# A change to a kernel

A Trainium2 kernel in Tile. Each change is traced through the code before it is run; then its result is given, and at the end why.

## The inputs

From the reference program:

~~~python
kernel_name = 'mk_gnn_preln_d2_gnn_r8_21e7b8'
~~~

The reference program's inputs, by name, type and shape:

~~~text
x: float32 [12500, 256]
src: int32 [200000]
dst: int32 [200000]
edge_weight: float32 [200000]
edge_weight1: float32 [200000, 1]
L0_gnn_weight: float32 [256, 256]
L1_gnn_Wq: float32 [256, 256]
L1_gnn_bq: float32 [256]
L1_gnn_Wk: float32 [256, 256]
L1_gnn_bk: float32 [256]
L1_gnn_Wv: float32 [256, 256]
L1_gnn_bv: float32 [256]
L1_gnn_Wo: float32 [256, 256]
L1_gnn_bo: float32 [256]
~~~

## The kernel

This version passes the check below. Parts that the changes do not touch are left out, as marked.

~~~python
import math
from contextlib import ExitStack
import concourse.bass as bass
from concourse import mybir
from concourse.masks import make_identity
F32 = mybir.dt.float32
I32 = mybir.dt.int32
U8 = mybir.dt.uint8
I16 = mybir.dt.int16
ALU = mybir.AluOpType
AF = mybir.ActivationFunctionType
AX = mybir.AxisListType
PSUM = bass.MemoryType.PSUM
DRAM = bass.MemoryType.DRAM
N, E, D, H, DH = 12500, 200000, 256, 8, 32
P = 128
G = 512
W = G // P
NG = (E + G - 1) // G
NBLK = (NG + P - 1) // P
TAIL = E - (NG - 1) * G
NPT = 3
NS = NPT * P
NB = 8
# ... lines 25 to 27 left out
PRE0 = 4
HC = 4
BIAS = 49152
SB = 4
SMT = ((-1, 0), (1, 1), (1, 2), (2, 2), (3, 0), (3, 0), (3, 2), (3, 2), (3, 2), (4, 0))
NQ = (N + P - 1) // P
# ... lines 34 to 47 left out
HR, CT = 38, 3
NHT = 4 * HR
GS = [(P - HR) * 4 // CT, P, P]
NGS = sum(GS)
# ... lines 52 to 58 stand in the diff
SCALE = float(DH) ** -0.5
def blk(g):
    return g // P, g % P
def sblk(g):
    b = 0
    while g >= GS[b]:
        g -= GS[b]
# ... lines 66 to 70 left out
class Gnn:
    def __init__(self, tc, ins, out):
        self.tc, self.nc, self.i, self.out = tc, tc.nc, ins, out
    def consts(self, cp):
# ... lines 75 to 77 left out
        it = cp.tile([P, P], I32, name="it")
# ... lines 79 to 81 left out
        ic = cp.tile([P, 1], I32, name="ic")
# ... lines 83 to 88 left out
        nc.vector.tensor_scalar(self.trash, self.pcol, float(N), None, op0=ALU.add)
# ... lines 90 to 94 left out
        nc.vector.tensor_reduce(self.selg, self.ident[:nb, :nb].rearrange("p (g h) -> p g h", h=H), op=ALU.add, axis=AX.X)
        nc.vector.tensor_reduce(self.selh, self.ident[:nb, :nb].rearrange("p (g h) -> p h g", h=H), op=ALU.add, axis=AX.X)
# ... lines 97 to 99 left out
    def sort_consts(self, it, ic):
        nc, kp = self.nc, self.k0
        ev = kp.tile([P, 1], I32, name="ev")
        nc.vector.tensor_scalar(ev, ic, 1, None, op0=ALU.bitwise_and)
        self.sgn = kp.tile([P, 1], F32, name="sgn")
        nc.vector.tensor_scalar(self.sgn, ev, -2.0, 1.0, op0=ALU.mult, op1=ALU.add)
        gr = kp.tile([P, P], I32, name="gr")
        nc.vector.tensor_scalar(gr, it, 1, None, op0=ALU.logical_shift_right)
        nc.vector.tensor_tensor(gr, gr, it, op=ALU.bitwise_xor)
        self.turn = kp.tile([P, 7, P], F32, name="turn")
        for j in range(7):
# ... lines 111 to 117 stand in the diff
        if b < NBLK - 1:
            nc.sync.dma_start(t, v[b * P * G:(b + 1) * P * G].rearrange("(p e) -> p e", e=G))
            return
        r = NG - 1 - b * P
# ... lines 122 to 125 left out
        if pad:
            nc.sync.dma_start(t[r:r + 1, TAIL:, None],
                              bass.AP(tensor=v.tensor, offset=v.offset + E - 1, ap=[[1, 1], [0, G - TAIL], [1, 1]]))
    def cols(self, rows, ng, outs):
        nc = self.nc
        pc = self.tp.tile([P, G], F32, name="tps", bufs=2).rearrange("p (w e) -> p w e", e=P)
        for w in range(W):
            nc.tensor.transpose(pc[:, w, :ng], rows[:ng, w * P:(w + 1) * P], self.ident[:ng, :ng])
        for o in outs:
            nc.scalar.copy(o[:, :ng, :].rearrange("p g w -> p w g"), pc[:, :, :ng])
    def prep_a(self, b):
        nc, cp, wp = self.nc, self.kp, self.wp
        ng = min(P, NG - b * P)
        si = wp.tile([P, G], I32, name="si", bufs=1)
        self.load_group_rows(si, self.i["src"], b, True)
        di = wp.tile([P, G], I32, name="di", bufs=1)
        self.load_group_rows(di, self.i["dst"], b, True)
        ei = wp.tile([P, G], F32, name="W")
        self.load_group_rows(ei, self.i["edge_weight"], b, False)
        if b < NPT:
            ki = wp.tile([P, G], I32, name="ki", bufs=1)
            nc.vector.tensor_scalar(ki, si, float(BIAS), None, op0=ALU.add)
            if b == 0:
                nc.vector.tensor_scalar(ki[:HR], ki[:HR], float(HBIAS - BIAS), None, op0=ALU.add)
# ... lines 150 to 155 left out
    def prep_c(self, b):
        nc, cp, wp = self.nc, self.kp, self.wp
# ... lines 158 to 165 left out
        nc.vector.tensor_scalar(gb[:, 3:4], df[:, 0:1], 1.0, None, op0=ALU.add)
        for j, c, o in ((4, PACE * (1 + 1e-5), -OL - 1), (5, PACE * (1 - 1e-5), OU)):
            v = gb[:, j:j + 1]
            nc.vector.tensor_scalar(v, self.pcol, c, c * (b * P + o), op0=ALU.mult, op1=ALU.add)
            nc.vector.tensor_scalar(v, v, 0.0, None, op0=ALU.max)
            nc.vector.tensor_scalar(v, v, v, None, op0=ALU.mult)
        nc.vector.tensor_scalar(gb[:, 0:1], df[:, 0:1], gb[:, 4:5], float(N - P), op0=ALU.max, op1=ALU.min)
        nc.vector.tensor_scalar(gb[:, 6:7], df[:, 0:1], gb[:, 4:5], gb[:, 5:6], op0=ALU.max, op1=ALU.min)
        gi = cp.tile([P, 7], I32, name=f"gi{b}")
# ... lines 175 to 185 left out
        l0 = self.l0r = self.k0.tile([P, G], F32, name="l0r")
# ... lines 187 to 191 left out
    def sort(self, b):
        nc, wp, tp = self.nc, self.wp, self.tp
# ... lines 194 to 196 left out
        def stage(d, flip=False, kp=None, vp=None, rows=False):
# ... lines 198 to 213 left out
            m = wp.tile([P, G // 2], I32, name="m").rearrange("p (n m) -> p n m", m=e)
# ... lines 215 to 225 left out
        def turned(t, apart=False):
# ... lines 227 to 230 left out
        for k in range(1, 10):
            stage(1 << (k - 1), True)
            yield
            for j in range(k - 2, -1, -1):
                stage(1 << j)
                yield
        for k in range(10, 17):
            own = b == 0 and k == 16
            kt, vt = turned(K, own), turned(V, own)
            K = wp.tile([P, G], F32, name="K")
            nc.vector.tensor_tensor(K.rearrange("p (w e) -> p w e", e=P), kt.rearrange("p (w e) -> p w e", e=P),
                                    self.turn[:, k - 10][:, None, :].to_broadcast([P, W, P]), op=ALU.mult)
            V = wp.tile([P, G], F32, name="W")
            nc.scalar.copy(V, vt)
            for j in range(k - 10, -1, -1):
                stage(1 << j, vp=vt if j == k - 10 else None, rows=True)
                yield
            if own:
                for d in (P, 2 * P):
                    stage(d, rows=True)
                    yield
            if k == 16:
                break
            kt, vt = turned(K), turned(V)
            K = wp.tile([P, G], F32, name="K")
            nc.scalar.copy(K, kt)
            V = wp.tile([P, G], F32, name="W")
            nc.scalar.copy(V, vt)
            stage(G // 2, kp=kt, vp=vt)
            yield
            for j in range(7, -1, -1):
                stage(1 << j)
                yield
        k0 = self.k0
        dT = k0.tile([P, G], I32, name=f"dT{b}")
        ki = K.bitcast(I32)
        nc.vector.tensor_scalar(dT, ki, (1 << 14) - 1, None, op0=ALU.bitwise_and)
        sp = wp.tile([P, G], I32, name="sp", bufs=1)
        nc.vector.tensor_scalar(sp, ki, 14, None, op0=ALU.logical_shift_right)
        sf = wp.tile([P, G], F32, name="spf", bufs=1)
        nc.vector.tensor_copy(sf, sp)
# ... lines 272 to 277 stand in the diff
        nc.scalar.copy(eT, V)
        yield
        rows = turned(sf)
        bc = wp.tile([P, 1], F32, name="bc", bufs=1)
        nc.vector.tensor_reduce(bc, rows, op=ALU.min, axis=AX.X)
        nc.vector.memset(bc[0:1], float(BIAS))
        gs = k0.tile([P, 1], I32, name=f"gs{b}")
        far = None
        if b == 1:
            far = k0.tile([P, 4], F32, name="far")
            nc.vector.tensor_scalar(far[:, 0:1], self.pcol, BPACE, float(BIAS - BM), op0=ALU.mult, op1=ALU.add)
            nc.vector.tensor_scalar(far[:, 1:2], far[:, 0:1], 2.0 * BM, None, op0=ALU.add)
            nc.vector.tensor_scalar(far[:, 2:3], bc, far[:, 0:1], far[:, 1:2], op0=ALU.max, op1=ALU.min)
            nc.vector.tensor_tensor(far[:, 3:4], far[:, 2:3], bc, op=ALU.not_equal)
            bc = far[:, 2:3]
        nc.vector.tensor_scalar(gs, bc, -float(BIAS), None, op0=ALU.add)
# ... lines 294 to 300 left out
        yield
# ... lines 302 to 304 left out
        fm = wp.tile([P, 4], F32, name="fm", bufs=1)
        nc.vector.tensor_reduce(fm[:, 0:1], cs, op=ALU.max, axis=AX.X)
        nc.vector.tensor_scalar(cs, cs, self.pcol, None, op0=ALU.is_equal)
        nc.vector.tensor_reduce(fm[:, 1:2], sT, op=ALU.max, axis=AX.X)
        nc.vector.tensor_scalar(fm[:, 2:3], bs[:, P - 1:], float(N - P + BIAS), None, op0=ALU.is_lt)
        nc.vector.tensor_scalar(fm[:, 3:4], fm[:, 1:2], float(P - 1), None, op0=ALU.is_gt)
        nc.vector.tensor_scalar(fm[:, 0:1], fm[:, 0:1], float(P), None, op0=ALU.is_gt)
        nc.vector.tensor_tensor(fm[:, 2:3], fm[:, 2:3], fm[:, 3:4], op=ALU.max)
        if far is not None:
            nc.vector.tensor_tensor(fm[:, 2:3], fm[:, 2:3], far[:, 3:4], op=ALU.max)
        nc.vector.tensor_tensor(self.fl[:, b, 0:1], fm[:, 0:1], fm[:, 2:3], op=ALU.max)
        self.part[b] = dT, eT, sT, gs, cs
# ... lines 317 to 320 left out
    def paced(self, B, at, n, first, pace, bias, margin):
        nc = self.nc
        lo = self.wp.tile([P, G], F32, name="pf", bufs=1)
        for j in range(0, n, P):
            m = min(P, n - j)
            nc.vector.tensor_scalar(lo[:, j:j + m], self.iof[:, :m], pace, bias - margin + pace * j, op0=ALU.mult, op1=ALU.add)
        nc.vector.tensor_tensor(B, at, lo[:, :n], op=ALU.max)
        nc.vector.tensor_scalar(lo[:, :n], lo[:, :n], 2.0 * margin, None, op0=ALU.add)
        nc.vector.tensor_tensor(B, B, lo[:, :n], op=ALU.min)
        nc.vector.tensor_tensor(lo[:, :n], B, at, op=ALU.not_equal)
        nc.vector.tensor_reduce(self.fm[:, first:first + 1], lo[:, :n], op=ALU.max, axis=AX.X)
        nc.vector.tensor_scalar(self.fm[:, first + 1:first + 2], B[:, n - 1:n], float(N - P + bias), None, op0=ALU.is_lt)
    def tile_bases(self, dT, sf, eT, turned):
        nc, k0, wp, tp = self.nc, self.k0, self.wp, self.tp
        rows = turned(sf)
        bc = wp.tile([P, W], F32, name="bc4", bufs=1)
        nc.vector.tensor_reduce(bc, rows.rearrange("p (w e) -> p w e", e=P), op=ALU.min, axis=AX.X)
        br = tp.tile([P, G], F32, name="tps", bufs=2)
        for w in range(W):
            nc.tensor.transpose(br[:, w * P:(w + 1) * P], bc[:, w:w + 1].to_broadcast([P, P]), self.ident)
        sT = k0.tile([P, G], F32, name="sT0")
        nc.scalar.copy(self.in_order(sT), self.by_col(sf))
# ... lines 343 to 348 stand in the diff
        self.paced(B, bs[:, NHT:].rearrange("p (j i) -> p j i", i=CT)[:, :, 0], n, 0, CPACE, BIAS, CM)
        gs = k0.tile([1, n], I32, name="gs0")
        nc.vector.tensor_scalar(gs, B[0:1], -float(BIAS), None, op0=ALU.add)
        st = sT[:, NHT:].rearrange("p (j i) -> p j i", i=CT)
        nc.vector.tensor_tensor(st, st, B[:, :, None].to_broadcast([P, n, CT]), op=ALU.subtract)
        cs = k0.tile([P, n], F32, name="cs0")
        self.part[0] = dT, eT, sT, gs, cs
        yield
        nc.vector.memset(cs[:, 0:1], -1.0)
        nc.vector.tensor_sub(cs[:, 1:], B[:, 1:], B[:, :n - 1])
        nc.vector.tensor_reduce(self.fm[:, 2:3], cs, op=ALU.max, axis=AX.X)
        nc.vector.tensor_scalar(cs, cs, self.pcol, None, op0=ALU.is_equal)
        self.hb = bs
    def hot_prep(self):
# ... lines 363 to 368 stand in the diff
        self.gh = k0.tile([1, n], I32, name="gh")
        nc.vector.tensor_scalar(self.gh, B[0:1], -float(HBIAS), None, op0=ALU.add)
        nc.vector.tensor_tensor(sT[:, :n], sT[:, :n], B, op=ALU.subtract)
        nc.vector.tensor_reduce(fm[:, 6:7], sT, op=ALU.max, axis=AX.X)
        mv = self.mv = self.cew.rearrange("p g w -> p (g w)")[:, :n]
        nc.vector.tensor_sub(bs[:, 1:n], B[:, 1:], B[:, :n - 1])
        nc.vector.tensor_reduce(fm[:, 5:6], bs[:, 1:n], op=ALU.max, axis=AX.X)
        nc.vector.tensor_tensor(mv[:, 1:], sT[:, :n - 1], bs[:, 1:n], op=ALU.is_equal)
        nc.vector.tensor_tensor(mv[:, 1:], mv[:, 1:], eT[:, :n - 1], op=ALU.mult)
        nd = self.nd = self.csf.rearrange("p g w -> p (g w)")[:, P + P // 2:P + P // 2 + n]
        nc.vector.tensor_scalar(self.in_order(nd), self.by_col(dT)[:, :, :, :HR], -1.0, None, op0=ALU.mult)
        nc.vector.tensor_reduce(fm[:, 7:8], nd, op=ALU.min, axis=AX.X)
        nc.vector.tensor_scalar(fm[:, 7:8], fm[:, 7:8], -1.0, None, op0=ALU.mult)
# ... lines 382 to 388 stand in the diff
        if i == 0:
            self.hx[c] = self.wp.tile([P, HC, D], F32, name="xh", bufs=3)
        v = self.hv[j] = nc.sync.value_load(self.gh[0:1, j:j + 1], min_val=max(0, int(HPACE * j - HM) - 1),
                                            max_val=min(N - 1, int(HPACE * j + HM) + 2))
        nc.sync.dma_start(self.hx[c][:, i], self.A[1][bass.ds(v, P), :])
    def hot_ones(self, j):
        nc = self.nc
        _, eT, sT, _, _ = self.part[0]
        h = self.ho[j] = self.wp.tile([P, D], F32, name="h", bufs=3)
        nc.scalar.activation(h[:, :P], self.iof, AF.Abs, bias=self.nd[:, j:j + 1])
        nc.scalar.activation(h[:, :P], h[:, :P], AF.Relu, bias=1.0, scale=-1.0)
        nc.vector.tensor_scalar(h[:, P:], self.iop, sT[:, j:j + 1], eT[:, j:j + 1], op0=ALU.is_equal, op1=ALU.mult)
    def hot_pair(self, j):
        nc = self.nc
        ps = self.hp[j] = self.tp.tile([P, G], F32, name="pt", bufs=1)
        h = self.ho[j]
        nc.tensor.matmul(ps[:, :P], h[:, :P], h[:, P:], start=True, stop=(j == 0))
        if j:
            nc.tensor.matmul(ps[:, 0:1], self.ho.pop(j - 1)[:, :P], self.mv[:, j:j + 1], start=False, stop=True)
# ... lines 408 to 414 stand in the diff
        self.nc.vector.tensor_add(x, self.hp.pop(j)[:, D:], x)
    def hot_store(self, j):
        c, i = divmod(j, HC)
        self.nc.sync.dma_start(self.AH[bass.ds(self.hv.pop(j), P), :], self.hx[c][:, i])
# ... lines 419 to 424 left out
        nc, wp = self.nc, self.wp
# ... lines 426 to 430 left out
    def ln_root(self, mv, r):
        sd = self.wp.tile([P, 2], F32, name="sd", bufs=5)
        self.nc.scalar.activation(sd[:r, 0:1], mv[:r, 1:2], AF.Sqrt, bias=self.eps[:r])
# ... lines 434 to 438 left out
    def ln_norm(self, xt, h, sd, r):
        self.nc.scalar.activation(h[:r], xt[:r], AF.Relu, bias=sd[:r, 1:2], scale=sd[:r, 0:1])
    def load_l0(self, g):
        nc, wp = self.nc, self.wp
        b, p = blk(g)
        v = nc.sync.value_load(self.gi[b][p:p + 1, 0:1], min_val=int((PACE * (g - OL - 1)) ** 2) - 2, max_val=N - P)
        hw = wp.tile([P, D], F32, name="hw")
        nc.sync.dma_start(hw, self.HW[bass.ds(v, P), :])
        sr = wp.tile([P, W, P], I16, name="sr")
        nc.sync.dma_start(sr.rearrange("p w e -> p (w e)"),
                          bass.AP(tensor=self.SR.tensor, offset=self.SR.offset + p * G, ap=[[0, P], [1, G]]))
        self.ld[g] = hw, sr
    def bank(self):
        return self.tp.tile([P, G], F32, name="pg", bufs=2)
    def group_l0(self, g):
        nc, wp = self.nc, self.wp
        p = blk(g)[1]
        hw, sr = self.ld.pop(g)
        S = wp.tile([P, W, P], F32, name="S", bufs=1)
# ... lines 458 to 461 left out
        for w in range(W):
            nc.vector.tensor_scalar(oh[:, w], self.iop, self.cl0[:, p, w:w + 1], self.cew[:, p, w:w + 1],
# ... lines 464 to 468 left out
        idx = wp.tile([P, W], I32, name="idx")
        nc.vector.tensor_tensor(idx, tr, self.csf[:, p], op=ALU.max)
        yield
        pct = self.bank().rearrange("p (w e) -> p w e", e=P)
        for w in range(W):
            nc.tensor.matmul(pct[:, w], oh[:, w], S[:, w], start=True, stop=True)
        yield
        ct = wp.tile([P, W, P], F32, name="ct", bufs=1)
        nc.scalar.copy(ct, pct)
        ms = wp.tile([P, W, D], F32, name="ms")
        for a in range(W // 2):
            pm = self.bank().rearrange("p (c d) -> p c d", d=D)
            for c in range(2):
                nc.tensor.matmul(pm[:, c], ct[:, 2 * a + c], hw, start=True, stop=True)
            yield
            nc.scalar.copy(ms[:, 2 * a:2 * a + 2], pm)
        for w in range(W):
            yield
            nc.gpsimd.indirect_dma_start(
                out=self.A[0], out_offset=bass.IndirectOffsetOnAxis(ap=idx[:, w:w + 1], axis=0),
                in_=ms[:, w], in_offset=None, compute_op=ALU.add)
    def hidden(self):
        nc, wp, tp = self.nc, self.wp, self.tp
# ... lines 492 to 499 stand in the diff
        def load(c):
            X[c] = wp.tile([P, HC, D], F32, name="xh", bufs=3)
            v, n = rows(self.i["x"], c)
            nc.sync.dma_start(X[c][:, :n], v)
            if N - (c * HC + n) * P < P and n < HC:
                nc.sync.dma_start(X[c][:N % P, n], self.i["x"][N - N % P:N])
        def tile_of(i):
            return divmod(i, HC) + (min(P, N - i * P),)
        def last(i):
            return i % HC == HC - 1 or i == nt - 1
        def stats(i):
            c, j, r = tile_of(i)
            if j == 0:
                M[c] = wp.tile([P, HC, 2], F32, name="mv4", bufs=4)
                if nt - c * HC <= HC:
                    nc.vector.memset(M[c], 1.0)
            k = chunks.index(c) + 1
            if j == 1 and k < nch:
                load(chunks[k])
            if j < HC - 1:
                nc.scalar.activation(junk[:r], X[c][:r, j], AF.Copy, scale=-1.0 / D, accum_out=M[c][:r, j, 0:1])
            else:
                st = wp.tile([P, 6], F32, name="st")
                nc.vector.bn_stats(st[:r], X[c][:r, j])
                nc.vector.bn_aggr(M[c][:r, j], st[:r])
                nc.vector.tensor_tensor(M[c][:r, j], M[c][:r, j], unit[:r], op=ALU.mult)
            T[i] = {}
        def square(i):
            c, j, r = tile_of(i)
            if j < HC - 1:
                nc.scalar.activation(junk[:r], X[c][:r, j], AF.Square, bias=M[c][:r, j, 0:1], accum_out=M[c][:r, j, 1:2])
        def root(i):
            c, j, r = tile_of(i)
            if last(i):
                R[c] = wp.tile([P, HC], F32, name="sd4", bufs=3)
                nc.scalar.activation(R[c][:, :j + 1], M[c][:, :j + 1, 1], AF.Sqrt, bias=self.eps, scale=1.0 / D)
        def scale(i):
            c, j, r = tile_of(i)
            if last(i):
                nc.vector.reciprocal(R[c][:, :j + 1], R[c][:, :j + 1])
# ... lines 540 to 549 stand in the diff
            r = tile_of(i)[2]
            ht = T[i]["ht"] = wp.tile([P, 2, P], F32, name="ht", bufs=3)
# ... lines 552 to 558 stand in the diff
            c, j, r = tile_of(i)
            if j == 0:
                Y[c] = wp.tile([P, HC, D], F32, name="yh")
            nc.scalar.activation(Y[c][:r, j], T.pop(i)["ph"][:r], AF.Copy, scale=R[c][:r, j:j + 1])
# ... lines 563 to 568 stand in the diff
        unit = self.k0.tile([P, 2], F32, name="unit")
        nc.vector.memset(unit[:, 0:1], -1.0)
# ... lines 571 to 581 stand in the diff
        return [(w * P + p, w * P + p) for w in range(W)]
    def load_s(self, g):
        nc = self.nc
# ... lines 585 to 592 stand in the diff
        oh = self.ohs[g] = self.wp.tile([P, W, P], F32, name="ohs")
        for w, (_, t) in enumerate(self.tiles(b, p)):
            c = slice(t, t + 1)
            self.nc.vector.tensor_scalar(oh[:, w], self.iop, sT[:, c], eT[:, c], op0=ALU.is_equal, op1=ALU.mult)
    def sum_s(self, g, mid=None):
        nc = self.nc
        b, p = sblk(g)
        oh, hg = self.ohs.pop(g), self.hg.pop(g)
        pg = self.pgs[g] = self.bank()[:, :D]
        n = len(self.tiles(b, p))
        for w in range(n):
            if p and w == n - 1:
                nc.tensor.matmul(pg[0:1], self.part[b][4][:, p:p + 1], self.wn[g - 1], start=False, stop=False)
            nc.tensor.matmul(pg, oh[:, w], hg[:, w], start=(w == 0), stop=(w == n - 1))
            if w == 1 and mid is not None:
                mid()
        self.wn.pop(g - 1, None)
    def window_s(self, g):
        b, p = sblk(g)
        gs = self.part[b][3]
        pace, m = ((CPACE, CM), (BPACE, BM), (0, N))[b]
        v = self.base[g] = self.nc.sync.value_load(gs[0:1, p:p + 1] if b == 0 else gs[p:p + 1, 0:1],
                                                   min_val=max(0, int(pace * p - m) - 1),
                                                   max_val=min(N - 1, int(pace * p + m) + 2))
        if b == 1:
            assert self.hs == NHT or HPACE * self.hs - HM - 3 > BPACE * p + BM + 3 + P
        tw = self.tw[g] = self.wp.tile([P, D], F32, name="tw", bufs=4)
        self.nc.sync.dma_start(tw, (self.A[0], self.AH, self.A[2])[b][bass.ds(v, P), :])
    def carry_s(self, g):
        b, p = sblk(g)
        if p < GS[b] - 1:
            wn = self.wn[g] = self.wp.tile([P, D], F32, name="wn")
            self.nc.scalar.copy(wn, self.pgs[g])
    def store_s(self, g):
        nc = self.nc
        ws = self.wp.tile([P, D], F32, name="ws", bufs=4)
        nc.vector.tensor_add(ws, self.pgs.pop(g), self.tw.pop(g))
        v = self.base.pop(g)
# ... lines 631 to 635 left out
        nc.sync.dma_start(self.A[1 + b][bass.ds(v, P), :], to)
        self.ss = g + 1
    def project_s(self, t):
        nc, wp, tp, X = self.nc, self.wp, self.tp, self.X
        def turn(X):
            X["pt"] = tp.tile([P, G], F32, name="pt", bufs=1)[:, :D].rearrange("p (k e) -> p k e", e=P)
            for k in range(2):
                nc.tensor.transpose(X["pt"][:, k], X["h"][:, k * P:(k + 1) * P], self.ident)
# ... lines 644 to 647 left out
        def stats(X):
            X["mv"] = self.ln_stats(X["x"], P)
        def root(X):
            X["sd"] = self.ln_root(X["mv"], P)
        def scale(X):
            self.ln_scale(X["sd"], X["mv"], P)
        def norm(X):
            X["h"] = wp.tile([P, D], F32, name="h", bufs=3)
            self.ln_norm(X["x"], X["h"], X["sd"], P)
        def turned(X):
# ... lines 658 to 660 left out
        def put(X):
# ... lines 662 to 668 left out
    def init_table(self, k, eng):
# ... lines 670 to 673 left out
        for j in range(ZC):
            s = slice(j * n, (j + 1) * n)
            yield lambda s=s: eng.dma_start(tv[:, s], xv[:, s])
    def zero_agg(self, z, eng):
# ... lines 678 to 681 left out
        for j in range(0, q, nz):
            n = min(nz, q - j)
            yield lambda j=j, n=n: eng.dma_start(av[:, j * w:(j + n) * w], z[:, :n * w])
        yield lambda: eng.dma_start(self.AG[P * q:], z[:m, :w])
    def prep_b(self):
        nc, cp, wp = self.nc, self.kp, self.wp
# ... lines 688 to 705 left out
        self.bias = self.wk.tile([P, 2, D], F32, name="bias", bufs=1)
# ... lines 707 to 711 left out
    def rows(self, t, c, n):
        return t[:NR0].rearrange("(p j) d -> p j d", p=P)[:, c * n:(c + 1) * n]
    def project(self):
        nc, wp, tp = self.nc, self.wp, self.tp
        for i in range(NQ):
# ... lines 717 to 724 left out
            pt = tp.tile([P, 2, P], F32, name="pt", bufs=2)
# ... lines 726 to 752 left out
        nc, wp = self.nc, self.wp
# ... lines 754 to 760 left out
        T, r = self.ot[i], min(P, N - i * P)
# ... lines 762 to 764 left out
        nc, wp = self.nc, self.wp
# ... lines 766 to 770 left out
    def out_turn(self, i):
        T, r = self.ot[i], min(P, N - i * P)
        T["at"] = self.wp.tile([P, 2, P], F32, name="at", bufs=1)
        self.normed_cols(T["an"], T["at"], r)
    def normed_cols(self, an, at, r):
        nc = self.nc
        pt = self.tp.tile([P, 2, D], F32, name="pq", bufs=3)[:, 0].rearrange("p (k e) -> p k e", k=2)
# ... lines 778 to 781 left out
        T, r = self.ot[i], min(P, N - i * P)
        T["po"] = self.mixed(T["at"], r)
    def out_add(self, i):
        T, r = self.ot[i], min(P, N - i * P)
# ... lines 786 to 812 left out
    def prep_s(self, b):
        nc, wp = self.nc, self.wp
# ... lines 815 to 819 left out
        pf = wp.tile([P, G], F32, name="pf", bufs=1)
# ... lines 821 to 834 left out
        nc.vector.tensor_scalar(t, sl, 0.0, float(QW), op0=ALU.is_equal, op1=ALU.mult)
# ... lines 836 to 843 left out
        nc.vector.tensor_tensor(t, pf, df, op=ALU.not_equal)
# ... lines 845 to 854 left out
        nc.vector.tensor_tensor(t, pf, df, op=ALU.is_gt)
        nc.vector.tensor_tensor(bad, bad, t, op=ALU.max)
        late = wp.tile([P, 2], F32, name="late")
# ... lines 858 to 865 left out
        nc.vector.tensor_scalar(t, self.l0r, 0.0, None, op0=ALU.is_lt)
        nc.vector.tensor_tensor(bad[:ng], bad[:ng], t[:ng], op=ALU.max)
        nc.vector.tensor_reduce(self.fl[:, b, 0:1], bad, op=ALU.max, axis=AX.X)
    def load_l1(self, g):
        nc, wp = self.nc, self.wp
        b, p = blk(g)
        i = g % SB
        if i == 0:
            ns = min(SB, NG - g)
# ... lines 875 to 886 left out
        for w in range(W):
            nc.gpsimd.indirect_dma_start(out=kv[:, w], out_offset=None, in_=self.KV,
                                         in_offset=bass.IndirectOffsetOnAxis(ap=self.csi[b][:, p, w:w + 1], axis=0))
# ... lines 890 to 894 left out
        nc.scalar.activation(oht, sl, AF.Abs, bias=self.npcol[:QW])
        nc.scalar.activation(oht, oht, AF.Relu, bias=1.0, scale=-1.0)
# ... lines 897 to 903 left out
        nc.scalar.activation(oh, oh, AF.Relu, bias=1.0, scale=-1.0)
        self.oh[g] = oh
    def similarity(self, g):
        nc, wp, tp = self.nc, self.wp, self.tp
# ... lines 908 to 920 left out
    def softmax_steps(self, k):
        nc, wp, tp = self.nc, self.wp, self.tp
        nb = min(NB, NG - k * NB)
        R = nb * H
        T = {}
# ... lines 926 to 954 left out
        def to_cols():
            pp = T["pp"] = tp.tile([P, W, NB, H], F32, name="pp", bufs=2)
# ... lines 957 to 973 left out
        nc, wp, tp = self.nc, self.wp, self.tp
# ... lines 975 to 1049 left out
    def merge_steps(self):
        nc, wp, tp = self.nc, self.wp, self.tp
        NR = 2 * NG
        KB = (NR + P - 1) // P
        R0 = NR - (KB - 1) * P
        pd = self.PD
        T = {}
# ... lines 1057 to 1063 left out
        def rows(k):
            return slice(R0 + (k - 1) * P, R0 + k * P) if k else slice(0, R0)
        def loads():
            pdr = self.NSL.rearrange("p b g w -> p (b g w)")[:, :KB * P]
            S = self.CI.rearrange("p b g w -> p (b g w)")[:, :KB * P].bitcast(F32).rearrange("p (k e) -> p k e", k=KB)
# ... lines 1069 to 1113 left out
        def factor_cols():
            pf = T["pf"] = tp.tile([P, G], F32, name="ps", bufs=1)[:, :KB * H].rearrange("p (k h) -> p k h", h=H)
# ... lines 1116 to 1122 left out
        def own_rows():
            T["xr"] = big(KB * D, KB)
            for k in range(KB):
                r = size(k)
                nc.gpsimd.indirect_dma_start(
                    out=T["xr"][:r, k], out_offset=None, in_=self.A[NPT],
                    in_offset=bass.IndirectOffsetOnAxis(ap=T["nid"][:r, k:k + 1], axis=0))
# ... lines 1130 to 1172 left out
    def output(self):
        nc, wp, tp = self.nc, self.wp, self.tp
        X, AN, O, AT = {}, {}, {}, {}
        def head(i):
# ... lines 1177 to 1190 left out
            pt = tp.tile([P, 2, P], F32, name="ptc", bufs=2)
            for k in range(2):
                nc.tensor.transpose(pt[:, k], AN[c][:, j, k * P:(k + 1) * P], self.ident)
            at = AT[i] = wp.tile([P, 2, P], F32, name="at")
            nc.scalar.copy(at, pt)
        def tail(i):
            c, j = divmod(i, CJ)
            at = AT.pop(i)
# ... lines 1199 to 1220 left out
    def flags(self):
        nc, wp = self.nc, self.wp
        r = wp.tile([P, 2], F32, name="flr")
        nc.vector.tensor_reduce(r, self.fl.rearrange("p b c -> p c b"), op=ALU.max, axis=AX.X)
        pt = self.tp.tile([P, G], F32, name="pt", bufs=1)[:2, :P]
        nc.tensor.transpose(pt, r, self.ident)
        m = wp.tile([2, 1], F32, name="flm")
        nc.vector.tensor_reduce(m, pt, op=ALU.max, axis=AX.X)
# ... lines 1229 to 1233 left out
        nc, wp = self.nc, self.wp
# ... lines 1235 to 1240 left out
    def gather(self, name, tab, idx, width):
        t = self.wp.tile([SW, width], F32, name=name, bufs=1)
        self.nc.gpsimd.indirect_dma_start(out=t, out_offset=None, in_=tab,
                                          in_offset=bass.IndirectOffsetOnAxis(ap=idx[:, 0:1], axis=0))
        return t
    def row_of(self, col):
        pt = self.tp.tile([SW, SW], F32, name="prow", bufs=1)
        self.nc.tensor.transpose(pt, col.to_broadcast([SW, SW]), self.ident[:SW, :SW])
        return pt
    def same(self, idx):
        nc, wp = self.nc, self.wp
        f = wp.tile([SW, 1], F32, name="sff", bufs=1)
        nc.vector.tensor_copy(f, idx)
        S = wp.tile([SW, SW], F32, name="sS", bufs=1)
# ... lines 1255 to 1259 left out
        first = wp.tile([SW, 1], I32, name="sfirst", bufs=1)
        nc.vector.tensor_tensor(first, cnt, f, op=ALU.max)
# ... lines 1262 to 1268 left out
        nc.gpsimd.indirect_dma_start(out=tab, out_offset=bass.IndirectOffsetOnAxis(ap=first[:, 0:1], axis=0),
                                     in_=t, in_offset=None, compute_op=ALU.add)
    def rest_l0(self):
        tc, nc, I = self.tc, self.nc, self.i
        with tc.tile_pool(name="ws", bufs=1) as self.wp, \
                tc.tile_pool(name="ps", bufs=1, space=PSUM) as self.tp:
            for f in self.init_table(NPT, nc.sync):
                f()
            with tc.For_i(0, E // SW, 1) as i:
# ... lines 1278 to 1280 left out
                S, first = self.same(si)
                self.add_rows(self.A[NPT], S, first, msg, D)
    def rest_l1(self):
        tc, nc, I = self.tc, self.nc, self.i
        with tc.tile_pool(name="ws", bufs=1) as self.wp, \
                tc.tile_pool(name="ps", bufs=1, space=PSUM) as self.tp:
# ... lines 1287 to 1296 left out
            with tc.For_i(0, E // SW, 1) as i:
# ... lines 1298 to 1303 left out
                nc.vector.tensor_reduce(sim, q.rearrange("p (h d) -> p h d", h=H), op=ALU.add, axis=AX.X)
                nc.sync.dma_start(self.SS[bass.ds(i * SW, SW), :], sim)
                S, first = self.same(di)
                nc.vector.tensor_scalar(S, S, 1.0, -NEG, op0=ALU.subtract, op1=ALU.mult)
                new = wp.tile([SW, H], F32, name="snew")
                for hh in range(H):
                    t = wp.tile([SW, SW], F32, name="smx")
                    nc.vector.tensor_tensor(t, self.row_of(sim[:, hh:hh + 1]), S, op=ALU.add)
                    nc.vector.tensor_reduce(new[:, hh:hh + 1], t, op=ALU.max, axis=AX.X)
                nc.vector.tensor_tensor(new, new, old, op=ALU.max)
                nc.gpsimd.indirect_dma_start(out=self.MT, out_offset=bass.IndirectOffsetOnAxis(ap=first[:, 0:1], axis=0),
                                             in_=new, in_offset=None)
            with tc.For_i(0, E // SW, 1) as i:
                si, di = self.edge_cols(i, (("s", I["src"], I32), ("d", I["dst"], I32)))
# ... lines 1318 to 1320 left out
                nc.sync.dma_start(sim, self.SS[bass.ds(i * SW, SW), :])
                nc.vector.tensor_sub(sim, sim, m)
                pv = wp.tile([SW, D + H], F32, name="spv")
                nc.scalar.activation(pv[:, D:], sim, AF.Exp, scale=SCALE)
# ... lines 1325 to 1327 left out
                S, first = self.same(di)
                self.add_rows(self.AG, S, first, pv, D + H)
    def layer0(self):
        tc, nc = self.tc, self.nc
        ET = mybir.EngineType
        with tc.tile_pool(name="k0", bufs=1) as self.k0, tc.tile_pool(name="w0", bufs=2) as self.wp, \
                tc.tile_pool(name="p0", bufs=1, space=PSUM) as self.tp:
# ... lines 1335 to 1338 left out
            self.w0 = self.k0.tile([P, 2, D], F32, name="w0")
            self.ld, self.part, self.hg, self.ohs, self.pgs, self.wn, self.tw, self.base, self.X = [{} for _ in range(9)]
            fill = list(self.init_table(0, nc.sync)) + [
                lambda t=t: nc.sync.dma_start(t[N:], self.zrow) for t in self.A + [self.AH]]
            fill2 = list(self.zero_agg(self.z[:, :D + H], nc.sync))
            todo = {}
            def at(t, *fs):
                todo.setdefault(t, []).extend(fs)
            for b in range(NBLK):
                at(154 + 20 * b, lambda b=b: self.prep_s(b))
            at(132, lambda: nc.sync.dma_start(self.Q[N:], self.zrow))
            at(133, lambda: nc.sync.dma_start(self.KV[N:], self.z[:, :2 * D]))
            at(1, self.hot_prep)
            at(240, self.prep_b)
            at(292, self.flags)
            def fills(n):
                for _ in range(n):
                    if fill:
                        fill.pop(0)()
            with tc.manual_schedule(engines={ET.SP, ET.PE, ET.DVE, ET.Activation, ET.Pool}):
                self.prep_a(0)
                self.KS = self.sort(0)
                next(self.KS)
# ... lines 1362 to 1373 stand in the diff
                    if s == 24:
                        for g in range(NS, NS + 2):
                            self.load_l0(g)
                        gs = list(range(NS, NG))
                    if s > 28:
                        if live is None and gs:
                            g = gs.pop(0)
                            live = self.group_l0(g)
                        if live is not None and next(live, self) is self:
                            live = None
                            if gs and gs[0] + 1 < NG:
                                self.load_l0(gs[0] + 1)
                    if s > 0:
                        fills(2)
# ... lines 1388 to 1401 stand in the diff
                        self.prep_a(b + 1)
                        self.prep_c(b + 1)
                        job = self.sort(b + 1)
                    if t < NGS:
                        if t + PRE0 < NGS:
                            self.load_s(t + PRE0)
# ... lines 1408 to 1411 left out
                    if job is not None and p > 3:
                        quota += 1.2 if b == 0 else 1.14
                        while quota >= 1.0:
                            quota -= 1.0
# ... lines 1416 to 1421 stand in the diff
                        self.store_s(t - 1)
                    if b == 2 and p == 0:
                        for g in range(t, t + 3):
                            self.window_s(g)
                    if hq:
                        self.hot_store(hq[0])
                        self.hs = hq.pop(0) + 1
                    while hl < min(NHT, due + 2) and t >= H0 - 2:
                        assert self.ss == GS[0] or CPACE * self.ss - CM - 3 > HPACE * hl + HM + 3 + P
                        self.hot_load(hl)
                        if hl == 0:
                            self.hot_ones(0)
                        hl += 1
                    todo_hot = due > (self.hs + len(hq))
                    mid = None
                    if todo_hot:
                        hj = self.hs
                        hq.append(hj)
                        mid = lambda: self.hot_pair(hj)
                    if t < NGS:
                        self.sum_s(t, mid)
                    if todo_hot:
# ... lines 1444 to 1454 stand in the diff
        tc, nc = self.tc, self.nc
        SP = mybir.EngineType.SP
        self.df, self.gb, self.gi, self.csi, self.nsl = {}, {}, {}, {}, {}
        with ExitStack() as es:
            cp = es.enter_context(tc.tile_pool(name="c", bufs=1))
            self.dp = es.enter_context(tc.tile_pool(name="dram", bufs=1, space=DRAM))
            self.kp = cp
            self.KV = self.dp.tile([N + P, 2 * D], F32, name="KV")
            self.Q = self.dp.tile([N + P, D], F32, name="Q")
# ... lines 1464 to 1469 stand in the diff
            self.PR = self.dp.tile([2 * NG, D + H], F32, name="PR")
            self.MT = self.dp.tile([N + P, H], F32, name="MT")
            self.SS = self.dp.tile([E, H], F32, name="SS")
            self.AG = self.dp.tile([N + P, D + H], F32, name="AG")
            self.NSL = cp.tile([P, NBLK, P, W], F32, name="nsl")
            self.CI = cp.tile([P, NBLK, P, W], I32, name="ci")
            self.ME = self.dp.tile([NBLK * 2 * P], F32, name="ME")
            self.fl = cp.tile([P, NBLK, 2], F32, name="fl")
            self.hx, self.hv, self.ho, self.hp, self.ha, self.hs, self.ss = {}, {}, {}, {}, {}, 0, 0
            self.pm = cp.tile([H, NBT * NB * 2], F32, name="pm")
            self.AH = self.dp.tile([N + P, D], F32, name="acch")
            self.A = [self.dp.tile([N + P, D], F32, name=f"acc{k}") for k in range(NPT + 1)]
            with tc.tile_pool(name="wk", bufs=1) as self.wk:
                self.layer0()
                hook(self, "l0")
                with tc.If(self.flag(0) > 0):
                    self.rest_l0()
                    with tc.tile_pool(name="wB", bufs=2) as self.wp, \
                            tc.tile_pool(name="pB", bufs=1, space=PSUM) as self.tp:
                        self.project()
            hook(self, "b")
            with tc.tile_pool(name="w1", bufs=2) as self.wp, tc.tile_pool(name="p1", bufs=1, space=PSUM) as self.tp:
# ... lines 1492 to 1495 left out
            with tc.If(self.flag(1) > 0):
                self.rest_l1()
                hook(self, "m")
                with tc.tile_pool(name="w3", bufs=3) as self.wp, tc.tile_pool(name="p3", bufs=1, space=PSUM) as self.tp:
# ... lines 1500 to 1522 left out
~~~

## The check

Each version is built for the chip and then run in the instruction-level simulator with its race detector on. The run must end, and the outputs must be finite and agree with the reference within bounds. A version can fail by a data race, a semaphore race, a deadlock, NaN or inf, wrong values, a read of memory that it has not written, or a refusal by the build. The simulator fills memory that was never written with NaN and refuses most reads of bytes that still belong to an earlier tile. Tile gives a tile its slot at its first write; tiles of one tag take their slots in the order in which the code first writes them, while other ready work may be reordered; a deadlock over slots is found when the kernel is built.

## Change 1, to the kernel above

~~~diff
--- before.py
+++ after.py
@@ -52,7 +52,10 @@
 HBIAS = BIAS - 16384
 CPACE, HPACE, BPACE = N / GS[0], N / NHT, N / P
 CM, HM, BM = 160, 240, 130
-H0, H1 = 66, 236
+H0, H1 = 84, 236
+NHA = 12
+HT0, HT1 = 5, 81
+NHS = 6
 NEG = -3.0e38
 EPS = 1e-5
 SW = 125
@@ -111,7 +114,8 @@
             bt = kp.tile([P, P], I32, name="bt", bufs=2)
             nc.vector.tensor_scalar(bt, gr, j, 1, op0=ALU.logical_shift_right, op1=ALU.bitwise_and)
             nc.vector.tensor_scalar(self.turn[:, j], bt, -2.0, 1.0, op0=ALU.mult, op1=ALU.add)
-        self.iop = self.tp.tile([P, G], F32, name="iop")[:, :P]
+        self.iopt = self.tp.tile([P, G], F32, name="iop")
+        self.iop = self.iopt[:, :P]
         nc.vector.tensor_copy(self.iop, self.iof)
     def load_group_rows(self, t, v, b, pad):
         nc = self.nc
@@ -272,6 +276,8 @@
         eT = k0.tile([P, G], F32, name=f"eT{b}")
         if b == 0:
             nc.scalar.copy(self.in_order(eT), self.by_col(V))
+            self.dA = self.l0r.bitcast(I32)
+            nc.vector.tensor_scalar(self.dA, dT, float(NHA * P - 1), None, op0=ALU.min)
             yield
             yield from self.tile_bases(dT, sf, eT, turned)
             return
@@ -343,6 +349,7 @@
         bs = wp.tile([P, G], F32, name="sf", bufs=1)
         nc.scalar.copy(self.in_order(bs), self.by_col(br))
         self.fm = k0.tile([P, 9], F32, name="fm0")
+        nc.vector.memset(self.fm, 0.0)
         nc.vector.memset(bs[:, NHT:NHT + 1], float(BIAS))
         n = GS[0]
         B = self.cl0.rearrange("p g w -> p (g w)")[:, :n]
@@ -363,6 +370,9 @@
         nc, k0, wp = self.nc, self.k0, self.wp
         dT, eT, sT, _, _ = self.part[0]
         bs, fm, n = self.hb, self.fm, NHT
+        far = wp.tile([P, G], F32, name="pf", bufs=1)
+        nc.vector.tensor_tensor(far, dT, self.dA, op=ALU.not_equal)
+        nc.vector.tensor_reduce(fm[:, 8:9], far, op=ALU.max, axis=AX.X)
         nc.vector.memset(bs[:, 0:1], float(HBIAS))
         B = self.csf.rearrange("p g w -> p (g w)")[:, :n]
         self.paced(B, bs[:, :n], n, 3, HPACE, HBIAS, HM)
@@ -382,7 +392,7 @@
         nc.vector.tensor_scalar(fm[:, 6:8], fm[:, 6:8], float(P - 1), None, op0=ALU.is_gt)
         nc.vector.tensor_scalar(fm[:, 5:6], fm[:, 5:6], float(P), None, op0=ALU.is_gt)
         nc.vector.tensor_scalar(fm[:, 2:3], fm[:, 2:3], float(P), None, op0=ALU.is_gt)
-        nc.vector.tensor_reduce(self.fl[:, 0, 0:1], fm[:, :8], op=ALU.max, axis=AX.X)
+        nc.vector.tensor_reduce(self.fl[:, 0, 0:1], fm, op=ALU.max, axis=AX.X)
     def hot_load(self, j):
         nc = self.nc
         c, i = divmod(j, HC)
@@ -408,7 +418,7 @@
         a = self.ha[j] = self.wp.tile([P, 2, P], F32, name="ht", bufs=3)
         nc.scalar.copy(a[:, 0], ps[:, :P])
     def hot_apply(self, j):
-        self.nc.tensor.matmul(self.hp[j][:, D:], self.ha.pop(j)[:, 0], self.w0[:, 0], start=True, stop=True)
+        self.nc.tensor.matmul(self.hp[j][:, D:], self.ha.pop(j)[:, 0], self.hr, start=True, stop=True)
     def hot_add(self, j):
         c, i = divmod(j, HC)
         x = self.hx[c][:, i]
@@ -492,8 +502,12 @@
         nt = (N + P - 1) // P
         X, Y, T, M, R = {}, {}, {}, {}, {}
         nch = (nt + HC - 1) // HC
-        chunks = list(range(nch - 2, nch)) + list(range(nch - 2))
+        na = NHA // HC
+        first = list(range(nch - 2, nch)) + list(range(na + NHS))
+        chunks = first + list(range(na + NHS, nch - 2))
         seq = [i for c in chunks for i in range(c * HC, min(nt, (c + 1) * HC))]
+        ns = sum(min(nt, (c + 1) * HC) - c * HC for c in first)
+        late = set(seq[ns:])
         def rows(t, c):
             n = min(HC * P, N - c * HC * P) // P
             return t[c * HC * P:(c * HC + n) * P].rearrange("(k p) d -> p k d", p=P), n
@@ -540,10 +554,14 @@
         def norm(i):
             c, j, r = tile_of(i)
             h = T[i]["h"] = wp.tile([P, D], F32, name="h", bufs=3)
-            nc.gpsimd.tensor_scalar(h[:r], X[c][:r, j], M[c][:r, j, 0:1], None, op0=ALU.add)
+            if i in late:
+                nc.scalar.activation(h[:r], X[c][:r, j], AF.Identity, bias=M[c][:r, j, 0:1])
+            else:
+                nc.gpsimd.tensor_scalar(h[:r], X[c][:r, j], M[c][:r, j, 0:1], None, op0=ALU.add)
         def turn(i):
             r = tile_of(i)[2]
-            pt = T[i]["pt"] = tp.tile([P, G], F32, name="pt", bufs=1)[:, :D].rearrange("p (k e) -> p k e", e=P)
+            T[i]["pp"] = self.iopt[:, P:P + D] if i in late else tp.tile([P, G], F32, name="pt", bufs=1)[:, :D]
+            pt = T[i]["pt"] = T[i]["pp"].rearrange("p (k e) -> p k e", e=P)
             for k in range(2):
                 nc.tensor.transpose(pt[:, k, :r], T[i]["h"][:r, k * P:(k + 1) * P], self.ident[:r, :r])
         def turned(i):
@@ -552,7 +570,7 @@
             nc.scalar.activation(ht[:, :, :r], T[i]["pt"][:, :, :r], AF.Relu)
         def mult(i):
             r = tile_of(i)[2]
-            ph = T[i]["ph"] = self.bank()[:, :D]
+            ph = T[i]["ph"] = T[i]["pp"] if i in late else self.bank()[:, :D]
             for k in range(2):
                 nc.tensor.matmul(ph[:r], T[i]["ht"][:, k, :r], self.w0[:, k], start=(k == 0), stop=(k == 1))
         def put(i):
@@ -563,6 +581,8 @@
             if j == HC - 1 or i == nt - 1:
                 v, n = rows(self.HW, c)
                 nc.sync.dma_start(v, Y[c][:, :n])
+                if c < na:
+                    nc.sync.dma_start(rows(self.HA, c)[0], Y[c][:, :n])
                 if r < P:
                     nc.sync.dma_start(self.HW[N - r:N], Y[c][:r, n])
         junk = tp.tile([P, G], F32, name="kp", bufs=1)[:, :D]
@@ -571,11 +591,23 @@
         nc.vector.memset(unit[:, 1:2], float(D))
         load(chunks[0])
         fs = ((turned, 6), (put, 8), (turn, 5), (mult, 7), (norm, 4), (scale, 4), (stats, 0), (square, 2), (root, 3))
-        for s in range(nt + 8):
+        for s in range(ns + 8):
             for f, k in fs:
-                if 0 <= s - k < nt:
+                if 0 <= s - k < ns:
                     f(seq[s - k])
             yield
+        self.ready = True
+        yield
+        junk = wp.tile([P, W, P], F32, name="ct", bufs=1).rearrange("p w e -> p (w e)")[:, :D]
+        ls = ((mult, 7, 0), (root, 3, 1), (scale, 4, 1), (stats, 0, 1), (square, 2, 1), (norm, 5, 1), (put, 7, 1),
+              (turn, 6, 2), (turned, 6, 2))
+        n = nt - ns
+        for s in range(n + 7):
+            for pos in range(3):
+                for f, k, at in ls:
+                    if at == pos and 0 <= s - k < n:
+                        f(seq[ns + s - k])
+                yield
     def tiles(self, b, p):
         if b == 0:
             return [(tile_col(t), t) for t in range(NHT + CT * p, NHT + CT * p + CT)]
@@ -585,8 +617,9 @@
         b, p = sblk(g)
         hg = self.hg[g] = self.wp.tile([P, W, D], F32, name="hg", bufs=PRE0 + 2)
         for w, (c, _) in enumerate(self.tiles(b, p)):
-            nc.gpsimd.indirect_dma_start(out=hg[:, w], out_offset=None, in_=self.HW,
-                                         in_offset=bass.IndirectOffsetOnAxis(ap=self.part[b][0][:, c:c + 1], axis=0))
+            ix, tab = (self.part[b][0], self.HW) if b else (self.dA, self.HA)
+            nc.gpsimd.indirect_dma_start(out=hg[:, w], out_offset=None, in_=tab,
+                                         in_offset=bass.IndirectOffsetOnAxis(ap=ix[:, c:c + 1], axis=0))
     def onehot_s(self, g):
         b, p = sblk(g)
         _, eT, sT, _, _ = self.part[b]
@@ -1362,12 +1395,13 @@
                 self.prep_c(0)
                 nc.sync.dma_start(self.w0, self.i["L0_gnn_weight"].rearrange("(k p) o -> p k o", p=P))
                 fills(2)
-                rest = [self.KS, self.hidden()]
-                s, gs, live = 0, [], None
-                while rest or live:
-                    for f in list(rest):
-                        if (f is self.KS or s * 85 % 100 < 85) and next(f, self) is self:
-                            rest.remove(f)
+                self.ready, HT = False, self.hidden()
+                s, gs, live, going = 0, [], None, True
+                while going or live or gs or not self.ready:
+                    if going:
+                        going = next(self.KS, self) is not self
+                    if not self.ready and (s < 24 or s * 40 % 100 < 40 or not going):
+                        next(HT)
                     if s == 3:
                         self.prep_a(NPT)
                         self.prep_c(NPT)
@@ -1388,14 +1422,24 @@
                     s += 1
                 for g in range(PRE0):
                     self.load_s(g)
-                nc.sync.dma_start(self.w0[:, 0], self.HW[:P])
+                self.hr = self.wp.tile([P, D], F32, name="hw")
+                nc.sync.dma_start(self.hr, self.HA[:P])
                 self.onehot_s(0)
                 for g in range(2):
                     self.window_s(g)
-                job, quota, hq, hl = None, 0.0, [], 0
+                job, quota, hq, hl, late, made = None, 0.0, [], 0, True, 0
+                def table(pos, t):
+                    nonlocal late, made
+                    goal = (3 * (NQ - NHA - 2 - HC - HC * NHS) + 21) * (t - HT0 + 1) / (HT1 - HT0)
+                    while late and made < goal and (pos is None or made % 3 == pos):
+                        made += 1
+                        late = next(HT, self) is not self
+                        if pos is not None:
+                            break
                 for t in range(NGS + 6):
                     b, p = sblk(t) if t < NGS else (NPT, t - NGS)
                     due = min(NHT, max(0, round((t - H0) * NHT / (H1 - H0))))
+                    table(0, t)
                     if hq:
                         self.hot_add(hq[0])
                     if p == 2 and b + 1 < NPT:
@@ -1416,6 +1460,7 @@
                             if next(job, self) is self:
                                 job, quota = None, 0.0
                                 break
+                    table(1, t)
                     if t + 2 < NGS and (sblk(t + 2)[0] < 2 or b == 2 and p > 0):
                         self.window_s(t + 2)
                     if 0 < t <= NGS:
@@ -1444,11 +1489,13 @@
                         self.hot_apply(hj)
                         if hj + 1 < NHT:
                             self.hot_ones(hj + 1)
+                    table(2, t)
                     self.project_s(t)
                     for f in todo.get(t, []):
                         f()
                     if t >= 122 and t % 2 == 0 and fill2:
                         fill2.pop(0)()
+                    assert not late or t < HT1
                 assert self.hs == NHT and not hq
                 assert job is None and not fill and not fill2
     def run(self, hook=lambda k, n: None):
@@ -1464,6 +1511,7 @@
             self.HT = self.dp.tile([P, 2, N + P], F32, name="HT")
             self.SR = self.dp.tile([NG - NS, G], I16, name="SR")
             self.HW = self.dp.tile([N, D], F32, name="HW")
+            self.HA = self.dp.tile([NHA * P, D], F32, name="HA")
             self.SL = self.dp.tile([NG, G], U8, name="SL")
             self.MK = self.dp.tile([NG, G + 4], F32, name="MK")
             self.PD = self.dp.tile([NBLK * 2 * P], F32, name="PD")
~~~

### Trace

1. The hunks, in order.
 - Constants: H0 goes from 66 to 84; NHA=12, HT0/HT1=5/81 and NHS=6 are new.
 - `iopt` names the whole PSUM bank whose first 128 columns are `iop`.
 - `dA` is an int32 view of `l0r`, holding dT clamped to 1535.
 - `fm` is zeroed, column 8 takes a dT/dA comparison (tag "pf"), and the reduce takes all nine columns.
 - `hot_apply` reads `hr` (tag "hw") where it read w0[:, 0].
 - `hidden` splits into an early and a late part. Late tiles use ScalarE for the norm, `iopt[:, P:P+D]` for PSUM, and tag "ct" for junk.
 - `put` also writes HA. `load_s` for b=0 gathers from HA with dA.
 - The prelude loop and `table()` pace the generator. HA is a new DRAM tile.

2. Chunk arithmetic. nt=98, nch=25, na=3. `first` is chunks 23, 24, 0..8, so ns = 4+2+36 = 42. The late part is chunks 9..22, n = 56, all full. In HA, `rows(self.HA, c)` for c=0..2 covers rows 0..511, 512..1023 and 1024..1535, exactly NHA*P=1536. All three chunks are early. The clamp at 1535 keeps every index in bounds.

3. Does the prelude end with HT at the right yield? The early loop yields 50 times; call 51 sets `ready` and yields. Calls run at s=0..23, then 2 of every 5 steps (s*40%100 takes 0,40,80,20,60), so ready falls near s=91. KS has 45 yields for k<10, 10..15 for k=10..15 (75) and 9 for k=16, plus a few, so about 133. `next(HT)` without a default stops once ready is set, so no StopIteration arises. Chunks 23 and 24 are stored by about s=14, before `load_l0` at s=24. The groups starting after s=28 finish well before `tile_bases` reuses cl0.

4. Does `table` finish before `assert not late or t < HT1`? The late part has 3*63=189 yields, and the 190th call ends it. The goal is 189*(t-4)/76. At t=5 the goal is 2.49 and made becomes 3. At t=6 it is 4.97, made 5. At t=7 only pos 2 matches, made 6. At t=8, 9; t=9, 12; t=12, 20; t=13, 21. In the middle, t=41 has goal 92.01 and made 93; t=42, 95; t=43, 96. Near the end, t=77 gives 182, t=78 gives 183, t=79 gives 186, t=80 gives 189. At t=81 the goal is 191.5, 189%3=0, and `table(0, t)` makes call 190, so late becomes False. The assert holds, with no turn to spare.

5. Who reads late HW rows? b=1 begins at group GS[0]=90*4//3=120, and `load_s(t + PRE0)` reaches it at t=116, after the last store at t=81. b=0 takes HA. `hr` reads HA[:128], the same values as HW[:128]. w0 is no longer overwritten, which the late `mult` needs.

6. Late pipeline. At step s: mult(s-7), then root(s-3), scale(s-4), stats(s), square(s-2), norm(s-5), put(s-7), then turn(s-6), turned(s-6). The single PSUM region holds pt(i), read by turned(i); mult(i) overwrites it next step; put(i) reads it before turn(i+1). For a chunk's j=0 at step x, put falls at x+7, and scale of its last tile is x+3+4=x+7, listed before put. R is therefore ready.

7. The shared bank: does `start=True` harm `iop`? The Trainium skill (PSUM) says only bits of the bank are cleared, not data, so columns 0..127 keep their values. Nothing accumulates there except k=0 then k=1 of one product. VectorE reads iop while TensorE writes and ScalarE reads columns 128..383: would that collide? Both views come from one tile, and Tile serialises any two engines on one bank of a tensor. Program order is acyclic, so among themselves these added waits form no cycle.

8. Slots. "xh" has 3: at stats index 4c+1 the chunks alive are c-1 (norm at 4c-4), c and c+1. "h" has 3: norm(i+1) precedes turn(i), so two late ones at most. Hot tiles take "h" and "xh" from t=82 (`t >= H0 - 2`), after the late part ended. "sd4", "mv4" and "yh" keep short lives: R(c) lasts until step 4c+10, when R(c+1) begins. "ht" goes from turned to mult of the next step. "ct" and "hw" are free once the groups are done. "pf" in `hot_prep` dies at its reduce, before `paced` takes it. The projection's exact stage order is left out; the printed stages suggest one such h.

9. `dA` over `l0r`: who still reads l0r? Of the printed lines, `prep_s` compares it with 0.0 by is_lt. The new bits are integers 0..1535, as fp32 tiny nonnegative values, so the result is 0. A guard for odd inputs is lost, but normal ones gave 0 already. The lines that fill l0r belong to the prelude; they are left out. The k0 tile with one slot is not remade later.

10. Is the clamp harmless to values? In block 0 the edge endpoints follow the square law of `PACE`: about 12500*(65536/200000)^2 = 1342, under 1536. Beyond that, column 8 raises the flag. Columns 0..7 are written by `paced` and the later lines, column 8 by the reduce, so the wider reduce reads nothing unwritten.

11. The moved asserts. due = t-84, and before its store hs = t-86. For b=1, p=t-118: at t=118, 32*82.24-243=2388 > 261. At t=237, hs=151: 12175 > 119*97.66+261=11882. At t=238 hs=152=NHT. The hot side: 104.17t-163 against 82.24(t-83)+371, true by a wide margin from t=82 on. All 152 are stored long before the loop's end.

12. Operands. Late norm uses AF.Identity with a [P,1] bias holding minus the mean, the same sum GpSimd made. ScalarE may read PSUM and write SBUF. `tensor_scalar` with min on values under 2^14 is exact in fp32. No new SBUF tag appears.

13. Weighing. The riskiest new access is TensorE writing into iop's bank beside VectorE reads; the common tile and Tile's bank tracking close it. The next is the tight end of `table`, which the count closes at t=81. What remains open are unprinted lines around l0r and the projection. The forecast is a pass.

Verdict before the run: it passes the check (chance of passing: 81 in 100).

### Result

The version passed the check. It also gave the right result on a Trainium2 chip.

## Why change 1 passed

A near version deadlocked:

~~~text
DeadlockException: Deadlock detected!
Tile h_7393 (needed by I-7394, InstActivation from kernel.py::406) is waiting for a slot of tag 'h' (without tag= or offset=, a tile's tag is its name) of pool 'w0' (bufs=3); all of that tag's slots are held by h_7171, h_7301, h_7357.
Tile pt_7397 (needed by I-7398, InstMatmult from kernel.py::564) is waiting for a slot of tag 'pt' (without tag= or offset=, a tile's tag is its name) of pool 'p0' (bufs=1); all of that tag's slots are held by pt_7386.
[cut]
~~~

From that version to this one (the hunks that bear on the fault; 2 others are left out):

~~~diff
--- before.py
+++ after.py
@@ -53,7 +53,8 @@
 CPACE, HPACE, BPACE = N / GS[0], N / NHT, N / P
 CM, HM, BM = 160, 240, 130
-H0, H1 = 81, 236
+H0, H1 = 84, 236
 NHA = 12
-HT0, HT1 = 5, 92
+HT0, HT1 = 5, 81
+NHS = 6
 NEG = -3.0e38
 EPS = 1e-5
@@ -114,5 +115,6 @@
             nc.vector.tensor_scalar(bt, gr, j, 1, op0=ALU.logical_shift_right, op1=ALU.bitwise_and)
             nc.vector.tensor_scalar(self.turn[:, j], bt, -2.0, 1.0, op0=ALU.mult, op1=ALU.add)
-        self.iop = self.tp.tile([P, G], F32, name="iop")[:, :P]
+        self.iopt = self.tp.tile([P, G], F32, name="iop")
+        self.iop = self.iopt[:, :P]
         nc.vector.tensor_copy(self.iop, self.iof)
     def load_group_rows(self, t, v, b, pad):
@@ -502,6 +504,6 @@
         nch = (nt + HC - 1) // HC
         na = NHA // HC
-        first = list(range(nch - 2, nch)) + list(range(na))
-        chunks = first + list(range(na, nch - 2))
+        first = list(range(nch - 2, nch)) + list(range(na + NHS))
+        chunks = first + list(range(na + NHS, nch - 2))
         seq = [i for c in chunks for i in range(c * HC, min(nt, (c + 1) * HC))]
         ns = sum(min(nt, (c + 1) * HC) - c * HC for c in first)
@@ -559,6 +561,6 @@
         def turn(i):
             r = tile_of(i)[2]
-            T[i]["pp"] = tp.tile([P, G], F32, name="pt", bufs=1)
-            pt = T[i]["pt"] = T[i]["pp"][:, :D].rearrange("p (k e) -> p k e", e=P)
+            T[i]["pp"] = self.iopt[:, P:P + D] if i in late else tp.tile([P, G], F32, name="pt", bufs=1)[:, :D]
+            pt = T[i]["pt"] = T[i]["pp"].rearrange("p (k e) -> p k e", e=P)
             for k in range(2):
                 nc.tensor.transpose(pt[:, k, :r], T[i]["h"][:r, k * P:(k + 1) * P], self.ident[:r, :r])
@@ -569,5 +571,5 @@
         def mult(i):
             r = tile_of(i)[2]
-            ph = T[i]["ph"] = T[i]["pp"][:, D:] if i in late else self.bank()[:, :D]
+            ph = T[i]["ph"] = T[i]["pp"] if i in late else self.bank()[:, :D]
             for k in range(2):
                 nc.tensor.matmul(ph[:r], T[i]["ht"][:, k, :r], self.w0[:, k], start=(k == 0), stop=(k == 1))
@@ -1429,5 +1431,5 @@
                 def table(pos, t):
                     nonlocal late, made
-                    goal = (3 * (NQ - NHA - 2 - HC) + 21) * (t - HT0 + 1) / (HT1 - HT0)
+                    goal = (3 * (NQ - NHA - 2 - HC - HC * NHS) + 21) * (t - HT0 + 1) / (HT1 - HT0)
                     while late and made < goal and (pos is None or made % 3 == pos):
                         made += 1
@@ -1494,5 +1496,5 @@
                     if t >= 122 and t % 2 == 0 and fill2:
                         fill2.pop(0)()
-                    assert not late or t < GS[0] - PRE0 - 3
+                    assert not late or t < HT1
                 assert self.hs == NHT and not hq
                 assert job is None and not fill and not fill2
~~~

The easiest place to break is the tags "h" and "pt" (w0 `bufs=3`, p0 `bufs=1`). The projection uses both. The hot tiles take "h" from t=82 (`hot_ones(0)`) and "pt" from t=85 (`hot_pair`).

In the near version the late hidden tiles also used both. Work was spread to HT1=92, while H0=81 let `hot_ones(0)` run at t=79. `turn` took a "pt" slot, and `mult` used its other half, so that slot stayed held until `put`. The message shows an activation waiting for an "h" slot with all three held, and a transpose-like matmul waiting for "pt", held by pt_7386. Counted through the printed lines and the diffs, kernel.py::406 is the first activation of `hot_ones` and kernel.py::564 is the transpose in `turn`; the message as shown does not print the rest of the cycle.

Several things differ here. Late tiles take `self.iopt[:, P:P + D]`, which needs no slot. NHS=6 moves 24 tiles into the prelude, leaving 56, and with HT1=81 call 190 of `table` ends the generator at t=81. That is before `t >= H0 - 2` opens at 82, and `assert not late or t < HT1` fixes it at build time. The rule comes from the code and the message: tiles of a tag take their slots in the order in which the code first writes them, and at each such first write a slot must be free or come free without work that waits behind that write.

Sharing iop's bank is safe because `start=True` clears bits, not data (the Trainium skill, PSUM), and Tile orders same-bank accesses of two different engines within a tensor; TensorE's own accesses keep queue order.

The trace in hindsight. Steps 4 and 8 decided it: the 189th yield falls at t=80 and call 190 ends the generator at t=81, one turn before hot tiles need "h". Step 7 closed the new PSUM sharing.

Step 5 is false in "after the last store at t=81": `put` of the last tile runs in step 62, position 1, so in call 188, which falls at t=80. The margin to t=116 only grows.

Step 3 (how long a group lasts), step 8 (the projection's stages) and step 9 (who fills l0r) rested partly on left-out lines. Step 10 used a square law whose PACE is not printed. The pass settles these doubts for the tested inputs, in the simulator and on the chip.

To carry over. When background work is spread into a loop whose stages share its slot tags, count its last call against the first turn at which another user takes those tags, and check which tiles stay held across turns.
